# A change to a kernel

A Trainium2 kernel in raw Bass. Each change is traced through the code before it is run; then its result is given, and at the end why.

## The inputs

The reference program's inputs, by name, type and shape:

~~~text
L0_attn_x: float32 [16, 256, 128]
L0_attn_Wq: float32 [1024, 128]
L0_attn_Wk: float32 [256, 128]
L0_attn_Wv: float32 [256, 128]
L0_attn_Wo: float32 [128, 1024]
L0_attn_qA: float32 [8, 128]
L0_attn_qB: float32 [1024, 8]
L0_attn_kA: float32 [8, 128]
L0_attn_kB: float32 [256, 8]
L0_attn_vA: float32 [8, 128]
L0_attn_vB: float32 [256, 8]
L0_attn_oA: float32 [8, 1024]
L0_attn_oB: float32 [128, 8]
L0_ffn_router_w: float32 [8, 128]
L0_ffn_router_b: float32 [8]
L0_ffn_lang_w: float32 [4, 128]
L0_ffn_lang_b: float32 [4]
L0_ffn_w1: float32 [8, 128, 512]
L0_ffn_b1: float32 [8, 512]
L0_ffn_w2: float32 [8, 512, 128]
L0_ffn_b2: float32 [8, 128]
L1_attn_W_qkv: float32 [128, 384]
L1_attn_b_qkv: float32 [384]
L1_attn_W_out: float32 [128, 128]
L1_attn_b_out: float32 [128]
L1_ffn_gw: float32 [128, 32]
L1_ffn_gb: float32 [32]
L1_ffn_w1: float32 [32, 128, 64]
L1_ffn_b1: float32 [32, 64]
L1_ffn_w3: float32 [32, 128, 64]
L1_ffn_b3: float32 [32, 64]
L1_ffn_w2: float32 [32, 64, 128]
L1_ffn_b2: float32 [32, 128]
L1_ffn_sw1: float32 [128, 128]
L1_ffn_sb1: float32 [128]
L1_ffn_sw3: float32 [128, 128]
L1_ffn_sb3: float32 [128]
L1_ffn_sw2: float32 [128, 128]
L1_ffn_sb2: float32 [128]
~~~

## The kernel

This version passes the check below. Parts that the changes do not touch are left out, as marked.

~~~python
from contextlib import ExitStack
import numpy as np
import concourse.bass as bass
from concourse import mybir
F32 = mybir.dt.float32
F32R = mybir.dt.float32r
U32 = mybir.dt.uint32
I32 = mybir.dt.int32
ACT = mybir.ActivationFunctionType
ALU = mybir.AluOpType
AX_X = mybir.AxisListType.X
P = 128
NB, S, D = 16, 256, 128
T = S // P
NQ, NKV, HD = 16, 4, 64
HALF = HD // 2
RANK = 8
LORA_SCALE = 16 / RANK
E0, H0, NLANG = 8, 512, 4
C0 = E0 * H0 // P
NH1, HD1, PAD1 = 16, 8, 32
G1 = NH1 * PAD1 // P
# ... lines 23 to 26 left out
LN_EPS = 1e-5
THETA = 10000.0
FILLS0, FILLS1 = [0, 1, 3, 5, 7, 9, 11], [12, 13, 14, 15]
QKV_ORDER = [(0, 2), (1, 2), (0, 0), (1, 0), (0, 1), (1, 1)]
B_ROUTE0, B_GATE1, B_QKV1, B_OUT1 = 0, 12, 44, 428
B_ALL = B_OUT1 + D
class Chain:
    def __init__(self, eng, sem):
        self.eng, self.sem, self.n = eng, sem, 0
    def link(self, ins):
        self.n += 1
        ins.then_inc(self.sem, 1)
        self.eng.wait_ge(self.sem, self.n)
def transformer_layers(nc, a, out):
    with ExitStack() as ctx:
        def sb(name, shape, dt=F32):
            return ctx.enter_context(nc.sbuf_tensor(name, shape, dt))
# ... lines 44 to 57 left out
        rope = sb("rope", [P, T, 4, HALF])
        ident = sb("ident", [P, P])
        iota = sb("iota", [P, E1])
        x_in = sb("x_in", [P, T, D])
        xres_x, xres_y = sb("xres_x", [P, T, D]), sb("xres_y", [P, T, D])
        y_out = sb("y_out", [P, T, D])
        stats, mv, rstd = sb("stats", [P, T, 6]), sb("mv", [P, T, 2]), sb("rstd", [P, T])
        var, newton = sb("var", [P, T]), sb("newton", [P, T])
        xn = sb("xn", [P, 2, T, D])
        xT = sb("xT", [P, S])
        xT_h, xT_l = sb("xT_h", [P, 3, S], F32R), sb("xT_l", [P, 3, S], F32R)
        q_stk = sb("q_stk", [P, T, NQ, 2 * HD])
        k_stk = sb("k_stk", [P, T, NKV, 2, 2 * HD])
        v0 = sb("v0", [P, T, NKV, HD])
        qT = sb("qT", [P, NQ, S], F32R)
        kT = sb("kT", [P, NKV, 2, S], F32R)
        nmax = sb("nmax", [P, 4, T])
        psums = sb("psums", [P, 4, T])
        rsums = sb("rsums", [P, 4, T])
        prob = sb("prob", [P, 3, T, S])
        probT = sb("probT", [P, 3, 2, S])
        hT = sb("hT", [P, 8, S])
        aT = hT
# ... lines 81 to 101 left out
        bank = [ctx.enter_context(nc.psum_tensor(f"bank{i}", [P, 512], F32)) for i in range(8)]
        w_loaded = ctx.enter_context(nc.semaphore("w_loaded"))
        wqkv0_loaded = ctx.enter_context(nc.semaphore("wqkv0_loaded"))
        stage_loaded = ctx.enter_context(nc.semaphore("stage_loaded"))
        stage_split = ctx.enter_context(nc.semaphore("stage_split"))
        zeroed = ctx.enter_context(nc.semaphore("zeroed"))
        lora_ready = ctx.enter_context(nc.semaphore("lora_ready"))
        lora_used = ctx.enter_context(nc.semaphore("lora_used"))
        setup_dve = ctx.enter_context(nc.semaphore("setup_dve"))
        y_stored = ctx.enter_context(nc.semaphore("y_stored"))
        spread_loaded = ctx.enter_context(nc.semaphore("spread_loaded"))
        sems = []
        def signal(name):
            sems.append(ctx.enter_context(nc.semaphore(name)))
            return sems[-1]
        x_loaded = signal("x_loaded")
        x_taken = signal("x_taken")
        y_free = signal("y_free")
# ... lines 120 to 132 left out
        qkv1_ready = signal("qkv1_ready")
        stacked1 = signal("stacked1")
        turned = signal("turned")
        turned_out = signal("turned_out")
        head_turned = signal("head_turned")
        head_turned_out = signal("head_turned_out")
        scores_psum = signal("scores_psum")
        max_ready = signal("max_ready")
        exp_ready = signal("exp_ready")
        rsum_ready = signal("rsum_ready")
        prob_ready = signal("prob_ready")
        probT_psum = signal("probT_psum")
        probT_ready = signal("probT_ready")
        heads_done = signal("heads_done")
        aT0_ready = signal("aT0_ready")
# ... lines 148 to 182 left out
        with nc.Block(no_gpsimd_drain=True) as block:
            @block.sync
            def _(sp):
                sp.dma_start(stage3[:, 0:NQKV0], a["wqkv0"]).then_inc(wqkv0_loaded, 16)
                for n, (_, _, src, st) in enumerate(splits):
                    if n >= 1:
                        sp.wait_ge(stage_split, n)
                    sp.dma_start(st[:, 0:src.shape[1]], src).then_inc(stage_loaded, 16)
            @block.scalar
            def _(act):
                for dst, src in loads:
                    act.dma_start(dst, src).then_inc(w_loaded, 16)
                act.dma_start(x_in[:, :, :], a["x"][0]).then_inc(w_loaded, 16)
                act.dma_start(bias[:, :], a["bias"].partition_broadcast(P)).then_inc(w_loaded, 16)
                act.dma_start(wo0[:, :, :], a["wo0"]).then_inc(w_loaded, 16)
                act.wait_ge(zeroed, 5)
                act.dma_start(b2_0[0:E0, :], a["b2_0"]).then_inc(w_loaded, 16)
                act.dma_start(b2_1[0:2 * E1 + 1, :], a["b2_1"]).then_inc(w_loaded, 16)
                act.wait_ge(w_loaded, 16 * n_loads)
            @block.gpsimd
            def _(pool):
                pool.memset(b2_0[:, :], 0.0).then_inc(zeroed, 1)
                pool.memset(b2_1[:, :], 0.0).then_inc(zeroed, 1)
                pool.memset(cw0[:, :, :], 0.0).then_inc(zeroed, 1)
                pool.memset(cw1[:, :, :], 0.0).then_inc(zeroed, 1)
                pool.memset(qkv1[:, :, 3 * D:], 0.0).then_inc(zeroed, 1)
            @block.tensor
            def _(pe):
                pe.wait_ge(w_loaded, 16 * n_loads)
                for j in range(3):
                    c = 512 * j
                    if j < 2:
                        mm = pe.matmul(bank[j][:, :], lora_a[:, 0:D], lora_b[:, c:c + 512], start=True, stop=True)
                    else:
                        pe.matmul(bank[2][:, 0:256], lora_a[:, D:2 * D], lora_b[:, c:c + 256], start=True, stop=True)
                        mm = pe.matmul(bank[2][:, 256:512], lora_a[:, 2 * D:3 * D], lora_b[:, c + 256:c + 512],
                                       start=True, stop=True)
                    mm.then_inc(lora_ready, 1)
                for j in range(NQ // 2):
                    c = 3 * D + j * P
                    mm = pe.matmul(bank[3 + j // 4][:, (j % 4) * D:(j % 4 + 1) * D], lora_a[:, c:c + P],
                                   lora_b[:, NQKV0:NQKV0 + D], start=True, stop=True)
                mm.then_inc(lora_ready, 1)
            @block.vector
            def _(dve):
                own = Chain(dve, setup_dve)
                dve.wait_ge(wqkv0_loaded, 16)
                wq = stage3[:, 0:NQKV0]
                for j in range(3):
                    dve.wait_ge(lora_ready, j + 1)
                    c = slice(512 * j, 512 * (j + 1))
                    own.link(dve.scalar_tensor_tensor(out=wq[:, c], in0=bank[j][:, :], scalar=LORA_SCALE,
                                                      in1=wq[:, c], op0=ALU.mult, op1=ALU.add))
                own.link(dve.tensor_copy(wqkv0_h[:, :], wq))
                own.link(dve.tensor_tensor(wqkv0_l[:, :], wq, wqkv0_h[:, :].bitcast(F32), ALU.subtract))
                dve.wait_ge(lora_ready, 4)
                dve.wait_ge(w_loaded, 16 * n_loads)
                for j in range(2):
                    w = wo0[:, 4 * j:4 * j + 4, :].rearrange("p c d -> p (c d)")
                    own.link(dve.scalar_tensor_tensor(out=w, in0=bank[3 + j][:, :], scalar=LORA_SCALE,
                                                      in1=w, op0=ALU.mult, op1=ALU.add))
                for n, (high, low, src, st) in enumerate(splits):
                    dve.wait_ge(stage_loaded, 16 * (n + 1))
                    raw = st[:, 0:src.shape[1]]
                    own.link(dve.tensor_copy(high, raw))
                    if low is not None:
                        own.link(dve.tensor_tensor(low, raw, high.bitcast(F32), ALU.subtract))
                    dve.sem_inc(stage_split, 1)
                dve.wait_ge(zeroed, 5)
                own.link(dve.memset(cw1[:, :, 2 * E1:2 * E1 + 1], 1.0))
        nc.sync.sem_inc(y_stored, 16)
        def one_turn(x_on, y_on, q_on, x_next=None, y_of=None):
            heads = [(0, h) for h in range(NQ) if x_on] + [(1, h) for h in range(NH1) if y_on]
            first1 = NQ if x_on else 0
            turned_base = NQ // 2 - 1 if x_on else 0
            def s_bank(h):
                return bank[(0, 1, 7)[h % 3]]
            def fill_bank(n):
                return bank[2 + n if not x_on else 6]
            with nc.Block(no_gpsimd_drain=True) as block:
                @block.sync
                def _(sp):
                    if x_on:
                        sp.wait_ge(x_taken, 1)
                        sp.dma_start(x_in[:, :, :], a["x"][bass.ds(sp.snap(x_next), 1)].rearrange("a p t d -> p (a t) d"))\
                            .then_inc(x_loaded, 16)
                    if y_on:
                        sp.wait_ge(y_stored, y_of * 16 + 16)
                        sp.sem_inc(y_free, 1)
                        sp.wait_ge(y_ready, 1)
                        sp.dma_start(out[bass.ds(sp.snap(y_of), 1)].rearrange("a p t d -> p (a t) d"), y_out[:, :, :])\
                            .then_inc(y_stored, 16)
                    if x_on:
                        sp.wait_ge(x_loaded, 16)
                @block.tensor
                def _(pe):
                    def turn_xn(s, dst):
                        for t in range(T):
                            pe.wait_ge(normed[s], t + 1)
                            tr = pe.transpose(dst[:, t * P:(t + 1) * P], xn[:, s % 2, t, :], ident[:, :])
                        tr.then_inc(xT_psum[s], 1)
                    def three(dst, lh, ll, rh, rl):
                        pe.matmul(dst, lh, rl, start=True, stop=False)
                        pe.matmul(dst, ll, rh, start=False, stop=False)
                        return pe.matmul(dst, lh, rh, start=False, stop=True)
                    def fill(n, blocks):
                        if x_on and n >= 1:
                            pe.wait_ge(turned_out, n)
                        for j, block_in in enumerate(blocks):
                            tr = pe.transpose(fill_bank(n)[:, j * P:(j + 1) * P], block_in, ident[:, :])
                        tr.then_inc(turned, 1)
                    def fill_q0(pair):
                        fill(pair - 1, [q_stk[:, t, 2 * pair + j, :] for j in range(2) for t in range(T)])
                    def fill_1(n):
                        stk, g = (k_stk1, q_stk1)[n // 2], n % 2 * 2
                        pe.wait_ge(stacked1, T)
                        fill(turned_base + n, [stk[:, t, 4 * (g + j):4 * (g + j) + 4, :].rearrange("p h c -> p (h c)")
                                               for j in range(2) for t in range(T)])
                    def scores0(h, dst):
                        if h >= 2:
                            pe.wait_ge(turned_out, h // 2)
                        kv = h // (NQ // NKV)
                        for t in range(T):
                            q = qT[:, h, t * P:(t + 1) * P]
                            pe.matmul(dst[:, t * S:(t + 1) * S], q, kT[:, kv, 1, :], start=True, stop=False)
                            mm = pe.matmul(dst[:, t * S:(t + 1) * S], q, kT[:, kv, 0, :], start=False, stop=True)
                        return mm
                    def outputs0(h, slot):
                        dst = bank[4 + h // 2 % 2][HD * (h % 2):HD * (h % 2 + 1), 0:S]
                        if h % 2 == 0 and h >= 4:
                            pe.wait_ge(aT0_ready, h // 2 - 1)
                        for k in range(2):
                            mm = pe.matmul(dst, v0[:, k, h // (NQ // NKV), :], probT[:, slot, k, :],
                                           start=(k == 0), stop=(k == 1))
                        return mm
                    def project0():
                        pe.wait_ge(turned_out, turned_base + (4 if y_on else 0))
                        pe.wait_ge(aT0_ready, NQ // 2)
                        for t in range(T):
                            for j in range(NQ // 2):
                                mm = pe.matmul(bank[6][:, t * D:(t + 1) * D], aT[:, j, t * P:(t + 1) * P],
                                               wo0[:, j, :], start=(j == 0), stop=(j == NQ // 2 - 1))
                        mm.then_inc(attn0_psum, 1)
                    def scores1(h, dst):
                        pe.wait_ge(turned_out, turned_base + 2 + h // 8 + 1)
                        rows = slice(PAD1 * (h % 4), PAD1 * (h % 4 + 1))
                        for t in range(T):
                            mm = pe.matmul(dst[:, t * S:(t + 1) * S], qT[rows, h // 4, t * P:(t + 1) * P],
                                           kT[rows, h // 8, h // 4 % 2, :], start=True, stop=True)
                        return mm
                    def outputs1(h, slot):
                        g, j = h // 4, h % 4
                        dst = bank[4 + g % 2][PAD1 * j:PAD1 * (j + 1), 0:S]
                        if j == 0 and g < 2 and x_on:
                            pe.wait_ge(aT0_ready, NQ // 2 - 1 + g)
                        if j == 0 and g >= 2:
                            pe.wait_ge(aT1_ready, g - 1)
# ... lines 340 to 343 left out
                    def router0(i):
# ... lines 345 to 348 left out
                        if i == 11:
# ... lines 350 to 353 left out
                            mm.then_inc(logits0_psum, 1)
                    if y_on and not x_on:
                        for n in range(4):
                            fill_1(n)
                    for i in range(len(heads) + 4 if heads else 0):
                        if x_on and i in FILLS0:
                            fill_q0(FILLS0.index(i) + 1)
                        if x_on and y_on and i in FILLS1:
                            fill_1(FILLS1.index(i))
                        if i < len(heads):
                            layer, h = heads[i]
                            if i >= 3:
                                pe.wait_ge(exp_ready, 2 * (i - 2))
                            (scores0, scores1)[layer](h, s_bank(i)).then_inc(scores_psum, 1)
                        if 2 <= i < len(heads) + 2:
                            n = i - 2
                            pe.wait_ge(prob_ready, 2 * (n + 1))
                            if n >= 2:
                                pe.wait_ge(probT_ready, n - 1)
                            for t in range(T):
                                for k in range(2):
                                    c = k * S + t * P
                                    tr = pe.transpose(bank[2 + n % 2][:, c:c + P],
                                                      prob[:, n % 3, t, k * P:(k + 1) * P], ident[:, :])
                            tr.then_inc(probT_psum, 1)
                        if i >= 4:
                            layer, h = heads[i - 4]
                            pe.wait_ge(probT_ready, i - 3)
                            (outputs0, outputs1)[layer](h, (i - 4) % 3).then_inc(heads_done, 1)
                        if x_on and y_on and i >= NQ:
                            router0(i - NQ)
                    if x_on and not y_on:
                        for i in range(NH1):
                            router0(i)
                    def project1():
# ... lines 389 to 415 left out
                    def turn_cw(cw, ready, psum):
                        pe.wait_ge(ready, 1)
                        for t in range(T):
                            tr = pe.transpose(bank[7][:, t * P:(t + 1) * P], cw[:, t, :], ident[:, :])
                        tr.then_inc(psum, 1)
                    if x_on:
                        for e in range(E0):
# ... lines 423 to 479 left out
                    def beside1(n):
# ... lines 481 to 505 left out
                        if q_on and n >= 5:
                            for m in ([n - 5] if n < 8 else [3, 4]):
# ... lines 508 to 517 left out
                                for j, block_in in enumerate(blocks):
                                    tr = pe.transpose(bank[7][:, j * P:(j + 1) * P], block_in, ident[:, :])
                                tr.then_inc(head_turned, 1)
                    if y_on:
                        up1(0)
# ... lines 523 to 526 left out
                        pe.wait_ge(cwT1_ready, 1)
                        pe.wait_ge(spread_loaded, y_of * 16 + 16)
                        spread1(1)
                        beside1(1)
# ... lines 531 to 539 left out
                        mm.then_inc(down1_done, 1)
                    else:
                        for n in range(9):
                            beside1(n)
                @block.scalar
                def _(act):
                    def exps(h):
                        act.wait_ge(max_ready, h + 1)
                        if h >= 3:
                            act.wait_ge(probT_psum, h - 2)
                        if h >= 4:
                            act.wait_ge(rsum_ready, h - 3)
                        for t in range(T):
                            act.activation(prob[:, h % 3, t, :], s_bank(h)[:, t * S:(t + 1) * S], ACT.Exp,
                                           bias=nmax[:, h % 4, t:t + 1],
                                           accum_out=psums[:, h % 4, t:t + 1]).then_inc(exp_ready, 1)
                    def copy_probT(h):
                        act.wait_ge(probT_psum, h + 1)
                        if h >= 3:
                            act.wait_ge(heads_done, h - 2)
                        act.activation(probT[:, h % 3, :, :].rearrange("p k s -> p (k s)"), bank[2 + h % 2][:, :],
                                       ACT.Copy).then_inc(probT_ready, 1)
                    def route_exp0(n):
                        act.wait_ge(route_in0, n + 1)
                        z = gate_z[:, :, 0:(NLANG, E0)[n]]
                        act.activation(z, z, ACT.Exp).then_inc(route_exp, 1)
                    for i in range(len(heads) + 5 if heads else 0):
                        if i < len(heads):
                            exps(i)
                        if 2 <= i < len(heads) + 2:
                            copy_probT(i - 2)
                        if x_on and 5 <= i < NQ + 5 and i % 2 == 1:
                            j = (i - 5) // 2
                            act.wait_ge(heads_done, 2 * j + 2)
                            act.activation(aT[:, j, :], bank[4 + j % 2][:, 0:S], ACT.Copy).then_inc(aT0_ready, 1)
                        i1 = i - first1
                        if y_on and i1 >= 8 and i1 % 4 == 0:
                            g = i1 // 4 - 2
                            act.wait_ge(heads_done, first1 + 4 * g + 4)
                            if x_on and g == 0:
                                act.wait_ge(attn0_psum, 1)
                            act.activation(aT[:, G1 + g, :], bank[4 + g % 2][:, 0:S], ACT.Copy,
                                           scale=float(1 / np.sqrt(D))).then_inc(aT1_ready, 1)
                        if x_on and y_on and i1 in (13, 15):
                            route_exp0((i1 - 13) // 2)
                    if x_on and not y_on:
                        route_exp0(0)
                        route_exp0(1)
                    if x_on:
                        for c in range(C0):
# ... lines 590 to 596 left out
                            if c == 15 and y_on:
                                act.wait_ge(route_in1, 1)
                                act.activation(gate_z[:, :, :], gate_z[:, :, :], ACT.Exp).then_inc(route_exp1, 1)
                    elif y_on:
                        act.wait_ge(route_in1, 1)
                        act.activation(gate_z[:, :, :], gate_z[:, :, :], ACT.Exp).then_inc(route_exp1, 1)
                    def silus(n):
                        for k in ([0] if n == 0 else [2 * n - 1, 2 * n]):
# ... lines 605 to 611 left out
                    def high_parts(m):
                        t, j = QKV_ORDER[m]
                        if j == 2:
                            act.wait_ge(rotating, m + 1)
                            act.activation(v0[:, t, :, :].rearrange("p h d -> p (h d)"), bank[5][:, 256:512],
                                           ACT.Copy).then_inc(v0_ready, 1)
                        act.wait_ge(rotated, m + 1)
                        if j == 2:
# ... lines 620 to 641 left out
                @block.gpsimd
                def _(pool):
                    if y_on:
                        pool.tensor_copy(xres_y[:, :, :], xres_x[:, :, :]).then_inc(handed, 1)
                        pool.wait_ge(attn1_psum, 1)
                        pool.dma_start(spread, a["spread"]).then_inc(spread_loaded, 16)
                    if q_on:
                        for m, (t, j) in enumerate(QKV_ORDER):
                            many = 8 if j < 2 else NKV
                            n = many * HD
                            xc = ra[:, 0:n].rearrange("p (h a d) -> p h a d", a=2, d=HALF)
                            xs = rb[:, 0:n].rearrange("p (h a d) -> p h a d", a=2, d=HALF)
                            o = ro[:, 0:n].rearrange("p (h a d) -> p h a d", a=2, d=HALF)
                            pool.wait_ge(rotating, m + 1)
                            if m >= 1:
                                pool.wait_ge(stacked0, m)
                            pool.tensor_tensor(o[:, :, 0, :], xc[:, :, 0, :], xs[:, :, 1, :], ALU.subtract)\
                                .then_inc(rotated_half, 1)
                            pool.tensor_tensor(o[:, :, 1, :], xs[:, :, 0, :], xc[:, :, 1, :], ALU.add)\
                                .then_inc(rotated, 1)
                            pool.wait_ge(rotated_half, m + 1)
                            pool.wait_ge(rotated, m + 1)
                            pool.wait_ge(high_ready, m + 1)
                            o = ro[:, 0:n].rearrange("p (h d) -> p h d", d=HD)
                            if j < 2:
                                stk = q_stk[:, t, 8 * j:8 * j + 8, :]
                                lo = pool.tensor_tensor(stk[:, :, HD:2 * HD].bitcast(F32R), o, stk[:, :, 0:HD],
                                                        ALU.subtract)
                            else:
                                for half in range(2):
                                    lo = pool.tensor_tensor(k_stk[:, t, :, 1, half * HD:(half + 1) * HD].bitcast(F32R),
                                                            o, k_stk[:, t, :, 0, 0:HD], ALU.subtract)
                            lo.then_inc(stacked0, 1)
                @block.vector
                def _(dve):
                    own = Chain(dve, dve_own)
                    link = own.link
                    def norm_stats(src):
                        for t in range(T):
                            link(dve.bn_stats(stats[:, t, :], src[:, t, :]))
# ... lines 682 to 687 left out
                    def norm_newton():
                        for _ in range(3):
                            link(dve.tensor_tensor(newton[:, :], rstd[:, :], rstd[:, :], ALU.mult))
                            link(dve.scalar_tensor_tensor(out=newton[:, :], in0=newton[:, :], scalar=-0.5,
                                                          in1=var[:, :], op0=ALU.mult, op1=ALU.mult))
                            link(dve.scalar_tensor_tensor(out=rstd[:, :], in0=newton[:, :], scalar=1.5,
                                                          in1=rstd[:, :], op0=ALU.add, op1=ALU.mult))
                    def norm_apply(s, src):
                        for t in range(T):
                            dve.tensor_scalar(xn[:, s % 2, t, :], src[:, t, :], mv[:, t, 0:1], rstd[:, t:t + 1],
                                              ALU.subtract, ALU.mult).then_inc(normed[s], 1)
                    def split_xT(s, src, slot, whole):
                        dve.wait_ge(xT_psum[s], 1)
                        if whole:
                            link(dve.tensor_copy(xT[:, :], src[:, 0:S]))
                            src = xT
                        link(dve.tensor_copy(xT_h[:, slot, :], src[:, 0:S]))
                        dve.tensor_tensor(xT_l[:, slot, :], src[:, 0:S], xT_h[:, slot, :].bitcast(F32), ALU.subtract)\
                            .then_inc(xT_ready[s], 1)
                    def softmax_steps(i):
                        if i < len(heads):
                            dve.wait_ge(scores_psum, i + 1)
                            if i >= 4:
                                dve.wait_ge(exp_ready, 2 * (i - 3))
                            dve.tensor_reduce(nmax[:, i % 4, :], s_bank(i)[:, :].rearrange("p (t s) -> p t s", t=T),
                                              AX_X, ALU.max, negate=True).then_inc(max_ready, 1)
                        if i >= 1:
                            h = i - 1
                            dve.wait_ge(exp_ready, 2 * (h + 1))
                            dve.reciprocal(rsums[:, h % 4, :], psums[:, h % 4, :]).then_inc(rsum_ready, 1)
                            dve.wait_ge(rsum_ready, h + 1)
                            for t in range(T):
                                dve.tensor_scalar(prob[:, h % 3, t, :], prob[:, h % 3, t, :],
                                                  rsums[:, h % 4, t:t + 1], None, ALU.mult)\
                                    .then_inc(prob_ready, 1)
                    def stack1(i):
                        if i >= 8:
                            return
                        part = [slice(HD1 * n, HD1 * (n + 1)) for n in range(4)]
                        t, n = i // 4, i % 4
                        q = qkv1[:, t, 0:D].rearrange("p (h e) -> p h e", e=HD1)
                        k = qkv1[:, t, D:2 * D].rearrange("p (h e) -> p h e", e=HD1)
                        qs, ks = q_stk1[:, t, :, :], k_stk1[:, t, :, :]
                        if n == 0:
                            for p in (0, 2):
                                link(dve.tensor_copy(qs[:, :, part[p]].bitcast(F32R), q))
                        if n == 1:
                            for p in (1, 3):
                                link(dve.tensor_tensor(qs[:, :, part[p]].bitcast(F32R), q, qs[:, :, part[0]],
                                                       ALU.subtract))
                        if n == 2:
                            for p in (0, 1):
                                link(dve.tensor_copy(ks[:, :, part[p]].bitcast(F32R), k))
                        if n == 3:
                            for p in (2, 3):
                                link(dve.tensor_tensor(ks[:, :, part[p]].bitcast(F32R), k, ks[:, :, part[0]],
                                                       ALU.subtract))
                            dve.sem_inc(stacked1, 1)
                    def g(k, n):
                        return gate_t[:, k, :, 0:n]
                    def sc(k):
                        return gate_s[:, k, :]
                    def wide(v, n):
                        return v.unsqueeze(2).to_broadcast([P, T, n])
# ... lines 752 to 767 left out
                    def route0(i):
                        if i == 6:
                            dve.wait_ge(attn0_psum, 1)
                            if y_on:
                                dve.wait_ge(handed, 1)
                            link(dve.tensor_tensor(xres_x[:, :, :], bank[6][:, 0:S].rearrange("p (t d) -> p t d", t=T),
                                                   x_in[:, :, :], ALU.add))
                            dve.sem_inc(x_taken, 1)
                            norm_stats(xres_x)
                        if i == 7:
                            norm_newton()
                            norm_apply(1, xres_x)
                        if i == 9:
                            split_xT(1, bank[6], 0, True)
                        if i == 11:
                            dve.wait_ge(logits0_psum, 1)
                            nr = NLANG + E0
                            b_route = bias[:, B_ROUTE0:B_ROUTE0 + nr].unsqueeze(1).to_broadcast([P, T, nr])
                            link(dve.tensor_tensor(g(0, nr), bank[6][:, 0:T * nr].rearrange("p (t n) -> p t n", t=T),
                                                   b_route, ALU.add))
                            softmax_in(g(0, NLANG), NLANG)
                            dve.sem_inc(route_in0, 1)
                        if i == 13:
                            dve.wait_ge(route_exp, 1)
                            softmax_out(NLANG, g(1, NLANG))
                            link(dve.tensor_tensor(g(2, NLANG - 1), g(1, NLANG - 1), gate_t[:, 1, :, 1:NLANG], ALU.add))
                            link(dve.tensor_copy(gate_t[:, 2, :, NLANG - 1:NLANG], gate_t[:, 1, :, NLANG - 1:NLANG]))
                        if i == 14:
                            for r in range(E0 // NLANG):
                                link(dve.scalar_tensor_tensor(out=gate_t[:, 3, :, r * NLANG:(r + 1) * NLANG],
                                                              in0=g(2, NLANG), scalar=0.1,
                                                              in1=gate_t[:, 0, :, (r + 1) * NLANG:(r + 2) * NLANG],
                                                              op0=ALU.mult, op1=ALU.add))
                            softmax_in(g(3, E0), E0)
                            dve.sem_inc(route_in0, 1)
                        if i == 16:
                            dve.wait_ge(route_exp, 2)
                            softmax_out(E0, g(4, E0))
                            top(0, g(4, E0), E0)
                            link(dve.tensor_tensor(sc(3), top8[:, 0, :, 0], top8[:, 0, :, 1], ALU.add))
                            link(dve.reciprocal(sc(4), sc(3)))
                            for k in range(2):
                                link(dve.tensor_tensor(sc(5 + k), top8[:, 0, :, k], sc(4), ALU.mult))
                                hit(g(5 + k, E0), 0, k, E0)
                                link(dve.tensor_tensor(g(7 + k, E0), g(5 + k, E0), wide(sc(5 + k), E0), ALU.mult))
                            link(dve.tensor_tensor(cw0[:, :, 0:E0], g(7, E0), g(8, E0), ALU.add))
                            dve.sem_inc(cw0_ready, 1)
                    def copy_turned(n, dst):
                        dve.wait_ge(turned, n + 1)
                        dve.tensor_copy(dst.rearrange("p a s -> p (a s)"), fill_bank(n)[:, :])\
                            .then_inc(turned_out, 1)
                    def copy_turned1(n):
                        g = n % 2 * 2
                        if x_on:
                            dve.wait_ge(scores_psum, NQ // 2)
                        copy_turned(turned_base + n, kT[:, n, :, :] if n < 2 else qT[:, g:g + 2, :])
                    if y_on and not x_on:
                        for i in range(8):
                            stack1(i)
                        for n in range(4):
                            copy_turned1(n)
                    for i in range(len(heads) + 1 if heads else 0):
                        if x_on and i in FILLS0:
                            n = FILLS0.index(i)
                            copy_turned(n, qT[:, 2 * n + 2:2 * n + 4, :])
                        softmax_steps(i)
                        if x_on and y_on and i in FILLS1:
                            copy_turned1(FILLS1.index(i))
                        if x_on and y_on:
                            stack1(i)
                            route0(i - NQ)
                    if x_on and not y_on:
                        for i in range(NH1 + 1):
                            route0(i)
                    def gate1(e):
                        if e == 0:
                            dve.wait_ge(attn1_psum, 1)
                            dve.wait_ge(handed, 1)
                            link(dve.tensor_tensor(xres_y[:, :, :], bank[6][:, 0:S].rearrange("p (t d) -> p t d", t=T),
                                                   xres_y[:, :, :], ALU.add))
                            link(dve.tensor_tensor(xres_y[:, :, :], xres_y[:, :, :],
                                                   bias[:, B_OUT1:B_OUT1 + D].unsqueeze(1).to_broadcast([P, T, D]),
# ... lines 850 to 948 left out
                    def weigh(n):
                        dve.wait_ge(spread_psum, n)
                        dve.wait_ge(gated_ready, 2 * n + 1)
                        if n >= 4:
                            dve.wait_ge(down1_done, n - 3)
                        dve.tensor_tensor(hT[:, 2 * (n % 4):2 * (n % 4) + 2, :], gated[:, n % 2, :, :],
                                          bank[4][:, :].rearrange("p (c s) -> p c s", c=2), ALU.mult)\
                            .then_inc(hid1_ready, 1)
# ... lines 957 to 1000 left out
                            weigh(n)
                        beside1(n)
                    if y_on:
                        dve.wait_ge(y_free, 1)
                        dve.wait_ge(down1_done, 10)
                        dve.tensor_tensor(y_out[:, :, :], bank[6][:, 0:S].rearrange("p (t d) -> p t d", t=T),
                                          xres_y[:, :, :], ALU.add).then_inc(y_ready, 1)
            nc.all_engine_barrier(sems_to_clear=range(sems[0].num, sems[-1].num + 1))
        one_turn(x_on=False, y_on=False, q_on=True)
        one_turn(x_on=True, y_on=False, q_on=True, x_next=1)
        with nc.Fori(1, NB) as b:
            one_turn(x_on=True, y_on=True, q_on=True, x_next=(b + 1) % NB, y_of=b - 1)
        one_turn(x_on=False, y_on=True, q_on=False, y_of=NB - 1)
        nc.sync.wait_ge(y_stored, 16 * (NB + 1))
def laid_out(i):
    f = np.float32
# ... lines 1017 to 1038 left out
    return {
# ... lines 1040 to 1062 left out
        "iota": np.tile(np.arange(E1, dtype=f), (P, 1)),
        "spread": spread.reshape(P, -1),
    }
def kernel(**inputs):
# ... lines 1067 to 1070 left out
    for name, v in laid_out({k: np.asarray(v) for k, v in inputs.items()}).items():
        arrays[f"in_{name}"] = np.ascontiguousarray(v)
        aps[name] = nc.dram_tensor(f"in_{name}", v.shape, F32, kind="ExternalInput").ap()
    out = nc.dram_tensor("out", (NB, P, T, D), F32, kind="ExternalOutput").ap()
# ... lines 1075 to 1078 left out
~~~

## The check

Each version is built for the chip and then run in the instruction-level simulator with its race detector on. The run must end, and the outputs must be finite and agree with the reference within bounds. A version can fail by a data race, a semaphore race, a deadlock, NaN or inf, wrong values, a read of memory that it has not written, or a refusal by the build. The simulator fills memory that was never written with NaN and refuses most reads of bytes that still belong to an earlier tile.

## Change 1, to the kernel above

~~~diff
--- before.py
+++ after.py
@@ -60,10 +60,9 @@
         iota = sb("iota", [P, E1])
         x_in = sb("x_in", [P, T, D])
         xres_x, xres_y = sb("xres_x", [P, T, D]), sb("xres_y", [P, T, D])
-        y_out = sb("y_out", [P, T, D])
         stats, mv, rstd = sb("stats", [P, T, 6]), sb("mv", [P, T, 2]), sb("rstd", [P, T])
         var, newton = sb("var", [P, T]), sb("newton", [P, T])
-        xn = sb("xn", [P, 2, T, D])
+        xn = sb("xn", [P, T, D])
         xT = sb("xT", [P, S])
         xT_h, xT_l = sb("xT_h", [P, 3, S], F32R), sb("xT_l", [P, 3, S], F32R)
         q_stk = sb("q_stk", [P, T, NQ, 2 * HD])
@@ -74,7 +73,7 @@
         nmax = sb("nmax", [P, 4, T])
         psums = sb("psums", [P, 4, T])
         rsums = sb("rsums", [P, 4, T])
-        prob = sb("prob", [P, 3, T, S])
+        prob = sb("prob", [P, 4, T, S])
         probT = sb("probT", [P, 3, 2, S])
         hT = sb("hT", [P, 8, S])
         aT = hT
@@ -134,6 +133,8 @@
         stacked1 = signal("stacked1")
         turned = signal("turned")
         turned_out = signal("turned_out")
+        turned1 = signal("turned1")
+        turned1_out = signal("turned1_out")
         head_turned = signal("head_turned")
         head_turned_out = signal("head_turned_out")
         scores_psum = signal("scores_psum")
@@ -254,11 +255,8 @@
         def one_turn(x_on, y_on, q_on, x_next=None, y_of=None):
             heads = [(0, h) for h in range(NQ) if x_on] + [(1, h) for h in range(NH1) if y_on]
             first1 = NQ if x_on else 0
-            turned_base = NQ // 2 - 1 if x_on else 0
             def s_bank(h):
                 return bank[(0, 1, 7)[h % 3]]
-            def fill_bank(n):
-                return bank[2 + n if not x_on else 6]
             with nc.Block(no_gpsimd_drain=True) as block:
                 @block.sync
                 def _(sp):
@@ -270,7 +268,7 @@
                         sp.wait_ge(y_stored, y_of * 16 + 16)
                         sp.sem_inc(y_free, 1)
                         sp.wait_ge(y_ready, 1)
-                        sp.dma_start(out[bass.ds(sp.snap(y_of), 1)].rearrange("a p t d -> p (a t) d"), y_out[:, :, :])\
+                        sp.dma_start(out[bass.ds(sp.snap(y_of), 1)].rearrange("a p t d -> p (a t) d"), xres_y[:, :, :])\
                             .then_inc(y_stored, 16)
                     if x_on:
                         sp.wait_ge(x_loaded, 16)
@@ -279,25 +277,30 @@
                     def turn_xn(s, dst):
                         for t in range(T):
                             pe.wait_ge(normed[s], t + 1)
-                            tr = pe.transpose(dst[:, t * P:(t + 1) * P], xn[:, s % 2, t, :], ident[:, :])
+                            tr = pe.transpose(dst[:, t * P:(t + 1) * P], xn[:, t, :], ident[:, :])
                         tr.then_inc(xT_psum[s], 1)
                     def three(dst, lh, ll, rh, rl):
                         pe.matmul(dst, lh, rl, start=True, stop=False)
                         pe.matmul(dst, ll, rh, start=False, stop=False)
                         return pe.matmul(dst, lh, rh, start=False, stop=True)
-                    def fill(n, blocks):
-                        if x_on and n >= 1:
+                    def fill(blocks):
+                        for j, block_in in enumerate(blocks):
+                            tr = pe.transpose(bank[6][:, j * P:(j + 1) * P], block_in, ident[:, :])
+                        return tr
+                    def fill_q0(n):
+                        if n >= 1:
                             pe.wait_ge(turned_out, n)
-                        for j, block_in in enumerate(blocks):
-                            tr = pe.transpose(fill_bank(n)[:, j * P:(j + 1) * P], block_in, ident[:, :])
-                        tr.then_inc(turned, 1)
-                    def fill_q0(pair):
-                        fill(pair - 1, [q_stk[:, t, 2 * pair + j, :] for j in range(2) for t in range(T)])
+                        fill([q_stk[:, t, 2 * n + 2 + j, :] for j in range(2) for t in range(T)]).then_inc(turned, 1)
                     def fill_1(n):
                         stk, g = (k_stk1, q_stk1)[n // 2], n % 2 * 2
-                        pe.wait_ge(stacked1, T)
-                        fill(turned_base + n, [stk[:, t, 4 * (g + j):4 * (g + j) + 4, :].rearrange("p h c -> p (h c)")
-                                               for j in range(2) for t in range(T)])
+                        if n == 0:
+                            pe.wait_ge(stacked1, T)
+                            if x_on:
+                                pe.wait_ge(turned_out, len(FILLS0))
+                        else:
+                            pe.wait_ge(turned1_out, n)
+                        fill([stk[:, t, 4 * (g + j):4 * (g + j) + 4, :].rearrange("p h c -> p (h c)")
+                              for j in range(2) for t in range(T)]).then_inc(turned1, 1)
                     def scores0(h, dst):
                         if h >= 2:
                             pe.wait_ge(turned_out, h // 2)
@@ -316,7 +319,9 @@
                                            start=(k == 0), stop=(k == 1))
                         return mm
                     def project0():
-                        pe.wait_ge(turned_out, turned_base + (4 if y_on else 0))
+                        pe.wait_ge(turned_out, len(FILLS0))
+                        if y_on:
+                            pe.wait_ge(turned1_out, 4)
                         pe.wait_ge(aT0_ready, NQ // 2)
                         for t in range(T):
                             for j in range(NQ // 2):
@@ -324,7 +329,7 @@
                                                wo0[:, j, :], start=(j == 0), stop=(j == NQ // 2 - 1))
                         mm.then_inc(attn0_psum, 1)
                     def scores1(h, dst):
-                        pe.wait_ge(turned_out, turned_base + 2 + h // 8 + 1)
+                        pe.wait_ge(turned1_out, 2 + h // 8 + 1)
                         rows = slice(PAD1 * (h % 4), PAD1 * (h % 4 + 1))
                         for t in range(T):
                             mm = pe.matmul(dst[:, t * S:(t + 1) * S], qT[rows, h // 4, t * P:(t + 1) * P],
@@ -355,9 +360,9 @@
                     if y_on and not x_on:
                         for n in range(4):
                             fill_1(n)
-                    for i in range(len(heads) + 4 if heads else 0):
+                    for i in range(len(heads) + 5 if heads else 0):
                         if x_on and i in FILLS0:
-                            fill_q0(FILLS0.index(i) + 1)
+                            fill_q0(FILLS0.index(i))
                         if x_on and y_on and i in FILLS1:
                             fill_1(FILLS1.index(i))
                         if i < len(heads):
@@ -365,8 +370,8 @@
                             if i >= 3:
                                 pe.wait_ge(exp_ready, 2 * (i - 2))
                             (scores0, scores1)[layer](h, s_bank(i)).then_inc(scores_psum, 1)
-                        if 2 <= i < len(heads) + 2:
-                            n = i - 2
+                        if 3 <= i < len(heads) + 3:
+                            n = i - 3
                             pe.wait_ge(prob_ready, 2 * (n + 1))
                             if n >= 2:
                                 pe.wait_ge(probT_ready, n - 1)
@@ -374,12 +379,12 @@
                                 for k in range(2):
                                     c = k * S + t * P
                                     tr = pe.transpose(bank[2 + n % 2][:, c:c + P],
-                                                      prob[:, n % 3, t, k * P:(k + 1) * P], ident[:, :])
+                                                      prob[:, n % 4, t, k * P:(k + 1) * P], ident[:, :])
                             tr.then_inc(probT_psum, 1)
-                        if i >= 4:
-                            layer, h = heads[i - 4]
-                            pe.wait_ge(probT_ready, i - 3)
-                            (outputs0, outputs1)[layer](h, (i - 4) % 3).then_inc(heads_done, 1)
+                        if i >= 5:
+                            layer, h = heads[i - 5]
+                            pe.wait_ge(probT_ready, i - 4)
+                            (outputs0, outputs1)[layer](h, (i - 5) % 3).then_inc(heads_done, 1)
                         if x_on and y_on and i >= NQ:
                             router0(i - NQ)
                     if x_on and not y_on:
@@ -545,12 +550,12 @@
                 def _(act):
                     def exps(h):
                         act.wait_ge(max_ready, h + 1)
-                        if h >= 3:
-                            act.wait_ge(probT_psum, h - 2)
+                        if h >= 4:
+                            act.wait_ge(probT_psum, h - 3)
                         if h >= 4:
                             act.wait_ge(rsum_ready, h - 3)
                         for t in range(T):
-                            act.activation(prob[:, h % 3, t, :], s_bank(h)[:, t * S:(t + 1) * S], ACT.Exp,
+                            act.activation(prob[:, h % 4, t, :], s_bank(h)[:, t * S:(t + 1) * S], ACT.Exp,
                                            bias=nmax[:, h % 4, t:t + 1],
                                            accum_out=psums[:, h % 4, t:t + 1]).then_inc(exp_ready, 1)
                     def copy_probT(h):
@@ -559,21 +564,28 @@
                             act.wait_ge(heads_done, h - 2)
                         act.activation(probT[:, h % 3, :, :].rearrange("p k s -> p (k s)"), bank[2 + h % 2][:, :],
                                        ACT.Copy).then_inc(probT_ready, 1)
+                    def copy_turned(n, dst):
+                        act.wait_ge(turned, n + 1)
+                        act.activation(dst.rearrange("p a s -> p (a s)"), bank[6][:, :], ACT.Copy)\
+                            .then_inc(turned_out, 1)
                     def route_exp0(n):
                         act.wait_ge(route_in0, n + 1)
                         z = gate_z[:, :, 0:(NLANG, E0)[n]]
                         act.activation(z, z, ACT.Exp).then_inc(route_exp, 1)
-                    for i in range(len(heads) + 5 if heads else 0):
+                    for i in range(len(heads) + 6 if heads else 0):
+                        if x_on and i in FILLS0:
+                            n = FILLS0.index(i)
+                            copy_turned(n, qT[:, 2 * n + 2:2 * n + 4, :])
                         if i < len(heads):
                             exps(i)
-                        if 2 <= i < len(heads) + 2:
-                            copy_probT(i - 2)
-                        if x_on and 5 <= i < NQ + 5 and i % 2 == 1:
-                            j = (i - 5) // 2
+                        if 3 <= i < len(heads) + 3:
+                            copy_probT(i - 3)
+                        if x_on and 6 <= i < NQ + 6 and i % 2 == 0:
+                            j = (i - 6) // 2
                             act.wait_ge(heads_done, 2 * j + 2)
                             act.activation(aT[:, j, :], bank[4 + j % 2][:, 0:S], ACT.Copy).then_inc(aT0_ready, 1)
                         i1 = i - first1
-                        if y_on and i1 >= 8 and i1 % 4 == 0:
+                        if y_on and i1 >= 9 and i1 % 4 == 1:
                             g = i1 // 4 - 2
                             act.wait_ge(heads_done, first1 + 4 * g + 4)
                             if x_on and g == 0:
@@ -642,6 +654,7 @@
                 @block.gpsimd
                 def _(pool):
                     if y_on:
+                        pool.wait_ge(y_free, 1)
                         pool.tensor_copy(xres_y[:, :, :], xres_x[:, :, :]).then_inc(handed, 1)
                         pool.wait_ge(attn1_psum, 1)
                         pool.dma_start(spread, a["spread"]).then_inc(spread_loaded, 16)
@@ -694,7 +707,7 @@
                                                           in1=rstd[:, :], op0=ALU.add, op1=ALU.mult))
                     def norm_apply(s, src):
                         for t in range(T):
-                            dve.tensor_scalar(xn[:, s % 2, t, :], src[:, t, :], mv[:, t, 0:1], rstd[:, t:t + 1],
+                            dve.tensor_scalar(xn[:, t, :], src[:, t, :], mv[:, t, 0:1], rstd[:, t:t + 1],
                                               ALU.subtract, ALU.mult).then_inc(normed[s], 1)
                     def split_xT(s, src, slot, whole):
                         dve.wait_ge(xT_psum[s], 1)
@@ -705,19 +718,21 @@
                         dve.tensor_tensor(xT_l[:, slot, :], src[:, 0:S], xT_h[:, slot, :].bitcast(F32), ALU.subtract)\
                             .then_inc(xT_ready[s], 1)
                     def softmax_steps(i):
+                        if i >= 2:
+                            h = i - 2
+                            dve.wait_ge(exp_ready, 2 * (h + 1))
+                            dve.reciprocal(rsums[:, h % 4, :], psums[:, h % 4, :]).then_inc(rsum_ready, 1)
                         if i < len(heads):
                             dve.wait_ge(scores_psum, i + 1)
                             if i >= 4:
                                 dve.wait_ge(exp_ready, 2 * (i - 3))
                             dve.tensor_reduce(nmax[:, i % 4, :], s_bank(i)[:, :].rearrange("p (t s) -> p t s", t=T),
                                               AX_X, ALU.max, negate=True).then_inc(max_ready, 1)
-                        if i >= 1:
-                            h = i - 1
-                            dve.wait_ge(exp_ready, 2 * (h + 1))
-                            dve.reciprocal(rsums[:, h % 4, :], psums[:, h % 4, :]).then_inc(rsum_ready, 1)
+                        if i >= 2:
+                            h = i - 2
                             dve.wait_ge(rsum_ready, h + 1)
                             for t in range(T):
-                                dve.tensor_scalar(prob[:, h % 3, t, :], prob[:, h % 3, t, :],
+                                dve.tensor_scalar(prob[:, h % 4, t, :], prob[:, h % 4, t, :],
                                                   rsums[:, h % 4, t:t + 1], None, ALU.mult)\
                                     .then_inc(prob_ready, 1)
                     def stack1(i):
@@ -812,24 +827,19 @@
                                 link(dve.tensor_tensor(g(7 + k, E0), g(5 + k, E0), wide(sc(5 + k), E0), ALU.mult))
                             link(dve.tensor_tensor(cw0[:, :, 0:E0], g(7, E0), g(8, E0), ALU.add))
                             dve.sem_inc(cw0_ready, 1)
-                    def copy_turned(n, dst):
-                        dve.wait_ge(turned, n + 1)
-                        dve.tensor_copy(dst.rearrange("p a s -> p (a s)"), fill_bank(n)[:, :])\
-                            .then_inc(turned_out, 1)
                     def copy_turned1(n):
                         g = n % 2 * 2
+                        dve.wait_ge(turned1, n + 1)
                         if x_on:
                             dve.wait_ge(scores_psum, NQ // 2)
-                        copy_turned(turned_base + n, kT[:, n, :, :] if n < 2 else qT[:, g:g + 2, :])
+                        dst = kT[:, n, :, :] if n < 2 else qT[:, g:g + 2, :]
+                        dve.tensor_copy(dst.rearrange("p a s -> p (a s)"), bank[6][:, :]).then_inc(turned1_out, 1)
                     if y_on and not x_on:
                         for i in range(8):
                             stack1(i)
                         for n in range(4):
                             copy_turned1(n)
-                    for i in range(len(heads) + 1 if heads else 0):
-                        if x_on and i in FILLS0:
-                            n = FILLS0.index(i)
-                            copy_turned(n, qT[:, 2 * n + 2:2 * n + 4, :])
+                    for i in range(len(heads) + 2 if heads else 0):
                         softmax_steps(i)
                         if x_on and y_on and i in FILLS1:
                             copy_turned1(FILLS1.index(i))
@@ -837,7 +847,7 @@
                             stack1(i)
                             route0(i - NQ)
                     if x_on and not y_on:
-                        for i in range(NH1 + 1):
+                        for i in range(NH1 + 2):
                             route0(i)
                     def gate1(e):
                         if e == 0:
@@ -1001,9 +1011,8 @@
                             weigh(n)
                         beside1(n)
                     if y_on:
-                        dve.wait_ge(y_free, 1)
                         dve.wait_ge(down1_done, 10)
-                        dve.tensor_tensor(y_out[:, :, :], bank[6][:, 0:S].rearrange("p (t d) -> p t d", t=T),
+                        dve.tensor_tensor(xres_y[:, :, :], bank[6][:, 0:S].rearrange("p (t d) -> p t d", t=T),
                                           xres_y[:, :, :], ALU.add).then_inc(y_ready, 1)
             nc.all_engine_barrier(sems_to_clear=range(sems[0].num, sems[-1].num + 1))
         one_turn(x_on=False, y_on=False, q_on=True)
~~~

### Trace

1. Hunks in order.
- `y_out` is removed; `xn` shrinks to [P, T, D], one slot.
- `prob` grows from 3 to 4 slots.
- New semaphores `turned1`, `turned1_out`, both cleared by the turn barrier.
- `turned_base` and `fill_bank` are removed; every fill goes to bank[6].
- The SP store reads `xres_y`.
- `turn_xn` reads `xn[:, t, :]`.
- `fill`, `fill_q0`, `fill_1` are rewritten with split counters.
- `project0` and `scores1` wait on `turned1_out`.
- PE loop: +5 trips, prob transposes lag 3, outputs lag 5, `prob` slot n % 4.
- ACT `exps`: `probT_psum` wait h - 3, slot h % 4.
- ACT gains `copy_turned` (bank[6] into `qT`); loop +6; `copy_probT` lag 3; aT0 copies at even i from 6; aT1 copies at i1 = 9, 13, 17, 21.
- Pool waits `y_free` before overwriting `xres_y`.
- `norm_apply` writes the single `xn`.
- DVE `softmax_steps`: reciprocal and scaling lag 2, slot h % 4.
- DVE loses `copy_turned`; `copy_turned1` uses the new semaphores; loops +2.
- The final add writes `xres_y` in place; DVE's `y_free` wait is dropped.

2. Is ACT's new write legal? `qT = sb("qT", [P, NQ, S], F32R)`, and ACT now runs `act.activation(dst..., bank[6][:, :], ACT.Copy)` into it. ScalarE reads PSUM and writes SBUF; shapes are [128, 512] on both sides. The Trainium skill does not say whether an activation may write float32r, or how it rounds compared with the DVE copy. `high_parts`, on ACT, is partly left out. No printed line refuses it; it stays a risk.

3. Space: `prob` +2048 B, `y_out` -1024 B, `xn` -1024 B per partition. Net zero. Two more semaphores.

4. Layer-0 fills, FILLS0 = [0,1,3,5,7,9,11]. PE i=0: fill n=0 writes bank[6], turned=1. ACT i=0 waits `turned` 1, writes qT heads 2..3, turned_out=1, then `exps(0)`. PE i=1: `pe.wait_ge(turned_out, n)` with n=1 guards bank[6]. ACT i=1 copies heads 4..5. PE `scores0(2)` waits turned_out 1; `scores0(4)` waits 2. n=6 at i=11 writes heads 14..15, and `scores0(14)` waits 7. PE fill at i=3 needs turned_out 2, given at ACT i=1, whose predecessor `exps(0)` needs only scores 0. No cycle.

5. Layer-1 fills with x_on, i=12..15. `fill_1(0)` waits `stacked1` 2 (DVE i=3 and 7) and `turned_out` 7, so ACT's last bank[6] read is complete. `fill_1(n)` waits `turned1_out` n. DVE i=12 runs `softmax_steps(12)` (scores 13, exp_ready 22), then `copy_turned1(0)`, which waits `turned1` 1. Does it overwrite live operands? n=0 writes kT kv 0, read by heads 0..3; n=1 kv 1, heads 4..7; n=2,3 write qT 0..3. `dve.wait_ge(scores_psum, NQ // 2)` covers heads 0..7. ACT's write of qT 2..3 precedes through turned_out 7, PE, `turned1`. `scores1(0)` at i=16 waits turned1_out 3, h=8 waits 4. Old value: 7+2+0+1 = 10, the same copy.

6. Last turn (y only): `fill_1(0..3)` now share bank[6], each after `turned1_out` n; DVE runs `stack1(0..7)`, then the four copies. Ping-pong, no cycle. Later bank[6] writers (`project1`, left out) come after `scores1(8)` has waited turned1_out 4 on PE, so bank[6] is free.

7. Softmax ring. PE i: scores i needs exp_ready 2(i-2), `exps(i-3)`, same bank (0,1,7)[i % 3]; DVE's max read of that bank precedes the exp through `max_ready`. Transpose n=i-3 needs prob_ready 2(n+1), made at DVE i-1, which needs scores i-1 and `exps(i-3)`. `exps(h)` needs probT_psum h-3: transpose h-4 done, at PE h-1, the same slot h % 4. For h=4: slot 0, probT_psum 1, correct. `copy_probT(h)` at ACT h+3 needs PE h+3's transpose and heads_done h-2 (outputs h-3, PE h+2, slot h % 3). Transpose n needs probT_ready n-1, copy n-2, at ACT n+1 = i-2, same bank 2 + n % 2. Outputs i-5 needs probT_ready i-4, copy i-5, at ACT i-2. All waits point backwards or to earlier work in the same trip.

8. `rsums`, `psums`. Reciprocal h then `dve.wait_ge(rsum_ready, h + 1)` before scaling. The reciprocal of h overwrites the `rsums` slot read by scaling h-4; it waits exp_ready 2(h+1), `exps(h)` waited probT_psum h-3, and transpose h-4 waited for that scaling. `exps(h)` waits rsum_ready h-3 before reusing `psums`. Ends with 32 heads: DVE i=33 handles h=31; PE i=34 transposes 31, i=36 outputs 31; ACT i=34 copies 31, i=37 (i1=21) gives g = 5-2 = 3, heads_done 32. i1=9 gives g=0. Counts are complete.

9. aT0. Copy j at ACT 6+2j needs heads_done 2j+2, outputs 2j+1 at PE 2j+6. `outputs0(4)` at PE 9 needs aT0_ready 1, ACT 6. j=7 at ACT 20. `outputs1(0)` at PE 21 needs aT0 7 (ACT 18); g=1 at PE 25 needs 8; g=2 at PE 29 needs aT1 1, ACT 25.

10. Does the lag collide with the router? `project0` waits `aT0_ready` 8, now at ACT 20, earlier ACT 19. ACT 20 needs outputs 15, issued at PE 20 before `router0(4)`; earlier it was PE 19, before `router0(3)`. Its call site is in `router0`, left out. If called at index 3 (PE 19), PE would block on aT0 8, which needs PE 20: a deadlock. If at index 4 or later, it passes. The printed bound is `route0` i == 6 waiting `attn0_psum` at DVE 22, so the index is at most about 6. The DVE steps 7, 9, 11 pair with `if i == 11` in `router0`. The PE loop now also reaches `router0(20)`, and DVE `route0(17)`, which matches no branch. The printed lines do not decide the call index.

11. Router couplings. ACT 25 waits `attn0_psum`; DVE 22 waits it after scaling h=20, which PE 23 needs. `route_exp0(0)` at ACT 29 needs DVE 27, which needs PE 27's `router0(11)`; DVE 29 waits route_exp 1 from ACT 29, whose `exps(29)` needs max 29, given earlier in DVE 29, and whose aT1 g=1 needs heads_done 24 at PE 28. ACT 31 needs DVE 30; DVE 32 needs ACT 31. Acyclic.

12. `xres_y`. The store of turn b is still in flight after the barrier. Next turn SP runs `sp.wait_ge(y_stored, y_of * 16 + 16)`: initial 16 plus 16 per store, so y_of=1 waits 32, the full first store. Pool's overwrite follows `y_free`. Cycle? SP first waits `x_taken`, raised in `route0(6)` after `dve.wait_ge(handed, 1)` when y_on. `handed` comes from Pool's copy, which now follows `pool.wait_ge(y_free, 1)`. `y_free` comes from `sp.sem_inc(y_free, 1)`, which stands after `sp.wait_ge(x_taken, 1)` in SP's stream. So SP waits x_taken, x_taken waits handed, handed waits y_free, y_free waits SP. `y_free`, `x_taken` are signals cleared at each barrier, so nothing is left over. Before the change only DVE's final add waited on `y_free`, well after `x_taken`.

13. When is it met? Turn 1 has neither flag; turn 2 has x_on only, so `handed` is not awaited. The first `Fori` trip (b=1, x_on and y_on) closes the cycle: DVE stops at i=22, Pool and SP at their first waits, and the other engines stall behind DVE.

14. Single `xn`: s=1 writes at `route0(7)`; the other writers, one of them in `norm_next`, and the `turn_xn` calls are left out, so a race in turn 2 cannot be shown.

15. Weighing. The float32r write and the `xn` reuse would be met earlier but are only possible; step 10 would itself be a deadlock. The cycle of step 12 holds on every schedule in the third turn. The run is expected to hang there.

Verdict before the run: it deadlocks (chance of passing: 3 in 100).

### Result

The version deadlocked.

~~~text
DeadlockException: Deadlock detected!
simulate(): machine quiescent with 7 timeline(s) still parked — deadlock:
  Core 0: SP waits for DVE, DVE waits for PL, PL waits for SP.
  The program has branches, so an instruction said to be still to come may never run.
  Core 0: SP is stuck at I-5157 (FusedRegOps, just before kernel.py:265): x_taken (Sem111) is 0 and must be >= 1. DVE I-3523 (EventSemaphore, just before kernel.py:694) would add 1, but comes 1 instruction after I-3521, where DVE is stuck.
  Core 0: DVE is stuck at I-3521 (TensorTensor, kernel.py:788): handed (Sem155) is 0 and must be >= 1. PL I-3249 (TensorCopy, kernel.py:658) would add 1, but PL is stuck at it; 1 more instruction would add to it.
  Core 0: PL is stuck at I-3249 (TensorCopy, kernel.py:658): y_free (Sem112) is 0 and must be >= 1. SP I-1775 (EventSemaphore, just before kernel.py:271) would add 1, but comes 3 instructions after I-5157, where SP is stuck; 1 more instruction would add to it.
  Core 0: ACT is stuck at I-2986 (EventSemaphore, just before kernel.py:558): max_ready (Sem144) is 23 and must be >= 24. DVE I-3304 (TensorReduce, kernel.py:729) adds 1 on each pass of its loop, and DVE is stuck in that loop at I-3521; 47 more instructions would add to it.
  Core 0: PE is stuck at I-2175 (EventSemaphore, just before kernel.py:381): prob_ready (Sem147) is 42 and must be >= 44. DVE I-3320 (TensorScalarPtr, kernel.py:735) adds 1 on each pass of its loop, and DVE is stuck in that loop at I-3521; 95 more instructions would add to it.
~~~

## Trying a fix

Step 12 found this fault: `x_taken` 0 of 1 holds SP, `handed` 0 of 1 holds DVE, and `y_free` 0 of 1 holds Pool. SP must raise `y_free` before waiting on `x_taken`; Pool's new wait must stay, because it protects the store's reads of `xres_y`.

~~~diff
--- before.py
+++ after.py
@@ -261,4 +261,7 @@
                 @block.sync
                 def _(sp):
+                    if y_on:
+                        sp.wait_ge(y_stored, y_of * 16 + 16)
+                        sp.sem_inc(y_free, 1)
                     if x_on:
                         sp.wait_ge(x_taken, 1)
@@ -266,6 +269,4 @@
                             .then_inc(x_loaded, 16)
                     if y_on:
-                        sp.wait_ge(y_stored, y_of * 16 + 16)
-                        sp.sem_inc(y_free, 1)
                         sp.wait_ge(y_ready, 1)
                         sp.dma_start(out[bass.ds(sp.snap(y_of), 1)].rearrange("a p t d -> p (a t) d"), xres_y[:, :, :])\
~~~

`y_free` now depends only on the previous turn's store, so Pool can raise `handed`, DVE can raise `x_taken`, and SP can go on. The store stays ordered before Pool's overwrite, and all counts and space stay the same. The remaining risk is a fault that the third turn had hidden, most likely the single `xn` between norms whose code is left out. The printed waits show no second cycle, so passing is likely. Chance of passing: 82 in 100.

The patched version passed the check.

The run confirms that raising `y_free` before the `x_taken` wait ends the cycle; the patched version was not run on a chip. It is a cure and keeps Pool's wait. In the turns with both flags on it adds no order that Pool's wait does not already impose, since `x_taken` already follows `handed`, `y_free` and so the `y_stored` wait. The forecast's doubt about the single `xn` rested on left-out lines.

## Why change 1 failed

The deciding rule shows in the messages, where SP's increment of `y_free` comes 3 instructions after the place where SP is stuck: each engine runs its stream in order, so an increment placed behind a wait cannot fire until that wait passes.

The SP order also stands in the passing kernel. There the only printed waiter on `y_free` was DVE's final add, well after `x_taken`, because `y_out` held the stored data.

A chip would hang too (not run): the Trainium skill's "Debugging Trainium Hangs" lists an unsatisfiable set of semaphore waits as a cause of hangs.

The trace in hindsight. Step 12 decided it, and step 13 rightly placed DVE at i = 22.

Steps 6, 10 and 14 rested on left-out lines (`project1`, `router0`, the other writers of `xn`); `norm_next`, named in step 14, appears in no printed line. Step 11 assumed that the left-out lines of `router0` add no further waits.

The first result settles step 10: DVE passed its `attn0_psum` wait and stopped on `handed`, so `project0` ran. The patched version keeps ACT's write into the float32r `qT` (step 2) and the single `xn` (step 14), so neither fails the check. Neither was run on a chip.

To carry over. When a wait on a signal moves to an earlier instruction or another engine, find where that signal's increment stands in its producer's stream. Follow every wait ahead of it back to see whether one depends on the newly gated instruction, for every combination of flags that the program uses.
